# A change to a kernel

A Trainium2 kernel in raw Bass. Each change is traced through the code before it is run; then its result is given, and at the end why.

## The inputs

The reference program's inputs, by name, type and shape:

~~~text
x: float32 [128, 64, 128]
ctx_1024: float32 [128, 64, 128]
mask_BxSxS2_bf1: bool [128, 64, 64]
g_xattn: float32 [4]
g_ffn: float32 [4]
L0_xattn_Wq: float32 [128, 1024]
L0_xattn_Wk: float32 [128, 1024]
L0_xattn_Wv: float32 [128, 1024]
L0_xattn_Wo: float32 [1024, 128]
L0_ffn_W_sw: float32 [128, 8]
L0_ffn_b_sw: float32 [8]
L0_ffn_W1: float32 [8, 128, 512]
L0_ffn_b1: float32 [8, 512]
L0_ffn_W2: float32 [8, 512, 128]
L0_ffn_b2: float32 [8, 128]
L1_xattn_wq: float32 [128, 128]
L1_xattn_bq: float32 [128]
L1_xattn_wk: float32 [128, 128]
L1_xattn_bk: float32 [128]
L1_xattn_wv: float32 [128, 128]
L1_xattn_bv: float32 [128]
L1_xattn_wo: float32 [128, 128]
L1_xattn_bo: float32 [128]
L1_ffn_w1: float32 [512, 128]
L1_ffn_b1: float32 [512]
L1_ffn_w2: float32 [128, 512]
L1_ffn_b2: float32 [128]
L2_xattn_Wq: float32 [128, 128]
L2_xattn_bq: float32 [128]
L2_xattn_Wk: float32 [128, 128]
L2_xattn_bk: float32 [128]
L2_xattn_Wv: float32 [128, 128]
L2_xattn_bv: float32 [128]
L2_xattn_Wo: float32 [128, 128]
L2_xattn_bo: float32 [128]
L2_ffn_router_kernel_DE: float32 [128, 8]
L2_ffn_kernel_gating_EDF: float32 [8, 128, 256]
L2_ffn_kernel_up_EDF: float32 [8, 128, 256]
L2_ffn_kernel_down_EFD: float32 [8, 256, 128]
L3_xattn_Wq: float32 [128, 128]
L3_xattn_bq: float32 [128]
L3_xattn_Wk: float32 [128, 128]
L3_xattn_bk: float32 [128]
L3_xattn_Wv: float32 [128, 128]
L3_xattn_bv: float32 [128]
L3_xattn_Wo: float32 [128, 128]
L3_xattn_bo: float32 [128]
L3_ffn_Wg: float32 [128, 8]
L3_ffn_W1: float32 [8, 128, 512]
L3_ffn_b1: float32 [8, 512]
L3_ffn_W2: float32 [8, 512, 128]
L3_ffn_b2: float32 [8, 128]
~~~

## The kernel

This version passes the check below. Parts that the changes do not touch are left out, as marked.

~~~python
from contextlib import ExitStack
import numpy as np
import concourse.bass as bass
from concourse import mybir
P = 128
ALU = mybir.AluOpType
ACT = mybir.ActivationFunctionType
F32 = mybir.dt.float32
BF16 = mybir.dt.bfloat16
U8 = mybir.dt.uint8
I32 = mybir.dt.int32
U32 = mybir.dt.uint32
AX = mybir.AxisListType
BATCH, SEQ, D = 128, 64, 128
TOKENS = BATCH * SEQ
TILES = TOKENS // P
# ... lines 17 to 31 left out
C_IDENT, C_TRI, C_ONES, C_JMASK, C_ECOL, C_BLK, C_ITEM = 0, 128, 256, 384, 388, 396, 412
# ... lines 33 to 52 left out
class Step:
# ... lines 54 to 60 left out
    def item(self, s):
        return self.t - s if self.i is None else self.i * self.unroll + (self.t - s)
# ... lines 63 to 86 left out
class Phase:
# ... lines 88 to 98 left out
    def sb(self, name, shape, dt=F32):
        return self.ctx.enter_context(self.nc.sbuf_tensor(f"{self.name}_{name}", shape, dt))
    def ps(self, name, shape, dt=F32):
        return self.ctx.enter_context(self.nc.psum_tensor(f"{self.name}_{name}", shape, dt))
# ... lines 103 to 107 left out
def load_inputs(nc, g, t):
    with ExitStack() as ctx:
        ph = Phase(nc, ctx, "setup")
# ... lines 111 to 125 left out
        def _(dve):
# ... lines 127 to 131 left out
            nc.vector.tensor_copy(g.const_bf[:, :], g.const[:, 0:384]).then_inc(tanh_done, 1)
class Head:
    def __init__(self, ph, g, rows):
        self.g, self.rows = g, rows
# ... lines 136 to 139 left out
    def load(self, sp, t, s):
        for k in range(2):
            if t.live(s):
                wait(sp, self.terms_done, t.done(s + 2))
                first = k * TOKENS + t.item(s) * 2 * P
                sp.dma_start(self.got[:, t.par(s), k, :, :], self.rows[first:first + 2 * P].rearrange("(t p) d -> p t d", p=P)).then_inc(
# ... lines 146 to 148 left out
        tiles = slice(t.item(s) * 2, t.item(s) * 2 + 2)
# ... lines 150 to 160 left out
class Weigh:
    def __init__(self, ph, g, gate_col, tot=None):
# ... lines 163 to 171 left out
        self.expert, self.row, self.used = ph.sb("weigh_expert", [P, TOP2_TILES]), ph.sb("weigh_row", [P, TOP2_TILES]), ph.sb("weigh_used", [P, TOP2_TILES])
# ... lines 173 to 184 left out
    def vector(self, nc, dve, tail):
        T, E, V = TILES, EXPERTS, nc.vector
        dve.wait_ge(tail.put_done, TILES // BATCH_TILES)
# ... lines 188 to 256 left out
class Router:
    def __init__(self, ph, g, w, bias, kind, slots, tiles):
        self.g, self.w, self.bias, self.kind, self.slots, self.tiles = g, w, bias, kind, slots, tiles
# ... lines 260 to 271 left out
        self.chosen, self.before, self.of_batch = ph.sb("chosen", wide, BF16), ph.sb("before", [P, EXPERTS], BF16), ph.sb("of_batch", [P, EXPERTS])
# ... lines 273 to 300 left out
    def totals(self, nc, dve):
        nc.vector.tensor_reduce(self.of_batch[:, :], self.chosen[:, :, :].rearrange("p t e -> p e t"), AX.X, ALU.add).then_inc(
# ... lines 303 to 305 left out
    def scatter(self, nc, pool, t, s):
# ... lines 307 to 310 left out
        if t.live(out):
            if self.slots_clear and t.t == out:
                pool.wait_ge(*self.slots_clear)
            for tile in range(t.item(out) * k, t.item(out) * k + k):
                for c in range(self.ks):
# ... lines 316 to 318 left out
                    pool.indirect_dma_start(
                        self.slots, bass.IndirectOffsetOnAxis(ap=g.put[c][:, tile:tile + 1], axis=0), g.row[:, tile, self.sent_cols], None,
# ... lines 321 to 333 left out
    def count(self, nc, pe, t, s, bank):
        tri, ones = self.g.const_bf[:, C_TRI:C_TRI + P], self.g.const_bf[:, C_ONES:C_ONES + P]
# ... lines 336 to 340 left out
        return nc.tensor.matmul(bank[:, 0:n], ones, self.before[:, :].unsqueeze(1).broadcast_to([P, BATCH_TILES, EXPERTS]),
                         start=False, stop=True)
    def transpose(self, nc, pe, t, s, out):
        wait(pe, self.xn_done, t.done(s + 2))
        for tile in range(self.tiles):
            last = nc.tensor.transpose(out[:, P * tile:P * tile + P], self.g.xn[:, t.item(s + 2) * self.tiles + tile, :], self.g.const[:, C_IDENT:C_IDENT + P])
        return last
# ... lines 348 to 354 left out
    def read_scores(self, nc, t, s, bank):
        k = self.tiles
        return nc.vector.tensor_copy(self.g.logits[:, bass.ds(t.item(s + 3) * k, k), :],
# ... lines 358 to 360 left out
    def dve(self, nc, dve, t, s, updated, n_updated, read, n_read):
        g, k, V = self.g, self.tiles, nc.vector
# ... lines 363 to 366 left out
        def tiles(s):
            return bass.ds(t.item(s) * k - (BATCH_TILES - k), BATCH_TILES)
        def over(a):
            return a.unsqueeze(1).broadcast_to([P, BATCH_TILES, EXPERTS])
        def over_experts(a):
            return a.unsqueeze(2).broadcast_to([P, BATCH_TILES, EXPERTS])
# ... lines 373 to 375 left out
        if t.live(s):
            wait(dve, updated, n_updated)
            for tile in range(k):
                last = V.bn_stats(self.st[:, t.par(s), tile, :], g.x[:, bass.ds(t.item(s) * k + tile, 1), :])
            last.then_inc(self.part, 1)
        if batch4:
            link = self.chain(slotted, "slots")
            wait(dve, read, n_read)
            if self.kind == "top2":
                then(V.tensor_tensor(self.ranked[:, :, :], self.counts[:, :, :], over(self.base[:, :]), ALU.add), *link())
            for c in range(self.ks):
                src = self.ranked if self.kind == "top2" else self.counts
                then(V.tensor_tensor(self.cand[:, :, :], self.hot[c][:, :, :], src[:, :, :], ALU.mult), *link())
                then(V.tensor_reduce(self.rank[:, :], self.cand[:, :, :], AX.X, ALU.add), *link())
                if self.kind != "top2":
# ... lines 391 to 395 left out
        if batch3:
# ... lines 397 to 399 left out
            V.tensor_reduce(self.of_batch[:, :], self.chosen[:, :, :].rearrange("p t e -> p e t"), AX.X, ALU.add)
            if self.bias is not None:
                then(V.tensor_tensor(logits, logits, over(self.bias_s[:, :]), ALU.add), *link())
            for c in range(self.ks):
                src = self.rest[:, :, :] if c else logits
                then(V.tensor_reduce(self.topv[:, :], src, AX.X, ALU.max), *link())
# ... lines 406 to 409 left out
                then(V.tensor_reduce(self.best[:, :], self.cand[:, :, :], AX.X, ALU.max), *link())
# ... lines 411 to 427 left out
        if t.live(s + 1):
            wait(dve, self.rstd_done, n1)
            for tile in range(k):
                last = V.tensor_scalar(
                    g.xn[:, t.item(s + 1) * k + tile, :], g.x[:, t.item(s + 1) * k + tile, :],
# ... lines 433 to 435 left out
        at = [0]
# ... lines 437 to 442 left out
def attention_split(nc, g, name, gate_col, wq, bq, wk, bk, wv, bv, wo, bo, kind, mask=None, head=None, stream=None, router=None, weights=None, out=None):
    ITEMS = TILES // 2
    SCALE = float(1.0 / np.sqrt(np.float32(8)))
    HIDE = float(2.0 ** 100)
    folded, stable = kind == "masked", kind == "stable"
    STAT, NORM, TURN, PROJ = 1, 2, 3, 4
    SCORE, PROB, OUT, STREAM = (5, 6, 7, 8) if stable else (5, 7, 8, 9)
    SLOTS_QK, SLOTS_CTX = 4, 8
    LAST = STREAM + 1
    with ExitStack() as ctx:
        ph = Phase(nc, ctx, name)
# ... lines 454 to 470 left out
        k_m = None if stable else ph.sb("k_m", [P, SLOTS_QK, 4, 256])
        val = ph.sb("val", [P, 2, 2, 16, 2, 9])
        prob_t = ph.sb("prob_t", [P, 2, 4, 512])
        soft = ph.sb("soft", [P, 2, 4, 512]) if stable else None
        if not stable:
            top, rest = ph.sb("top", [P, 4, 8]), ph.sb("top_rest", [P, 4, 8])
            split, top_d = ph.sb("split", [P, 4, 4, 8], BF16), ph.sb("top_d", [P, 2, 8, P], BF16)
        recip, ctx_out = ph.sb("recip", [P, 2, 16]), ph.sb("ctx_out", [P, 2, 2, D])
        ctx_out_t = None if folded else ph.sb("ctx_out_t", [P, 2, 2, 2, 64])
        if mask is not None:
            mask_raw = ph.sb("mask_raw", [P, 2, TILES, 64], U8)
            hide = ph.sb("hide", [P, 2, TILES, 64], BF16)
        X, Z = ph.ps("X", [P, 4, 512]), ph.ps("Z", [P, 4, 512])
        if weigh:
            weigh.tot = X[:, 0, 0:EXPERTS]
        QK = X[:, 0, :] if stable else Z[:, 0, :]
        XV = X[:, 1, :] if stable else Z[:, 1, :]
        O = X[:, 2, :] if stable else Z[:, 2, :]
        TOP, RANKS = X[:, 0, 0:P], X[:, 3 if stable else 0, 256:384]
        TURNED = X[:, 0 if stable else 3 if folded else 2, :]
        OUT_BIAS_BANK = 3 if stable else 1
        WO = X[:, 1:3, 0:P] if folded else X[:, 3 if stable else 1, 0:256].rearrange("p (t d) -> p t d", t=2)
        (weights_in, cleared, widened, bias_filled, bias_copied, bias_chained, ready, hidden, stats_part, stats_done, eps_done, rstd_done, xn_done, xv_filled, xv_drained, qk_filled, q_ready, qk_drained,
         scored, s_filled, top_done, hi_done, rest_done, mid_done, split_done, top_filled, diag_done, p_filled, relu_done, plus_done, log_done, prob_done, joined,
         o_filled, recip_done, o_drained, turned_filled, turned_drained, wo_filled, wo_drained, ranks_filled, ranks_drained) = ph.sems(
            "weights_in cleared widened bias_filled bias_copied bias_chained ready hidden stats_part stats_done eps_done rstd_done xn_done xv_filled xv_drained qk_filled q_ready qk_drained "
# ... lines 497 to 503 left out
        ident = g.const[:, C_IDENT:C_IDENT + P]
        ones_bf = g.const_bf[0:3, C_ONES:C_ONES + P]
# ... lines 506 to 508 left out
        XV_BEATS, TURNED_FROM = ITEMS + PROB - TURN, T0 + 2 if folded else OUT
# ... lines 510 to 518 left out
        def _(sp):
            def tokens(a, s, t):
                return a[t.item(s) * 2 * P:t.item(s) * 2 * P + 2 * P].rearrange("(t p) d -> p t d", p=P)
            def step(t):
                if t.live(0) and x_in:
                    sp.dma_start(g.x[:, t.item(0) * 2:t.item(0) * 2 + 2, :], tokens(stream, 0, t)).then_inc(x_in[t.par(0, 8)], 16)
                if t.live(0) and head:
                    head.load(sp, t, 0)
                if t.live(2):
                    wait(sp, xv_filled, beats(t.t - 10 + PROB, TURN, XV_BEATS) if t.t >= 10 else 0)
                    slot = t.par(2, SLOTS_CTX)
                    sp.dma_start(ctx_t[:, slot, :], g.ctx_t[:, t.item(2) * 256:t.item(2) * 256 + 256]).then_inc(ctx_in[slot], 16)
# ... lines 531 to 537 left out
                if t.live(STREAM + 1) and out is not None:
                    wait(sp, wo_drained, t.done(STREAM + 1))
                    sp.dma_start(tokens(out, STREAM + 1, t), g.x[:, t.item(STREAM + 1) * 2:t.item(STREAM + 1) * 2 + 2, :]).then_inc(x_stored, 16)
            for t in range(2):
                step(Step(sp, ITEMS, t))
            sp.dma_start(wq_s[:, :], wq).then_inc(weights_in, 16)
            sp.dma_start(wk_s[:, :], wk).then_inc(weights_in, 16)
            sp.dma_start(wv_s[:, :], wv).then_inc(weights_in, 16)
            sp.dma_start(bq_s[:, :], bq).then_inc(weights_in, 16)
            sp.dma_start(bk_s[:, :], bk).then_inc(weights_in, 16)
            if folded:
                sp.dma_start(bias[:, 0, :], bv.partition_broadcast(3)).then_inc(weights_in, 16)
                sp.dma_start(bias[:, 1, :], bo.partition_broadcast(3)).then_inc(weights_in, 16)
                for h in range(2):
                    sp.dma_start(wo_s[64 * h:64 * h + 64, :, :], wo).then_inc(weights_in, 16)
                for h in range(2):
                    sp.dma_start(mask_raw[:, h, :, :], mask[h]).then_inc(weights_in, 16)
            else:
                sp.dma_start(bv_s[:, :], bv.unsqueeze(1)).then_inc(weights_in, 16)
                sp.dma_start(bo_s[:, :], bo.unsqueeze(0)).then_inc(weights_in, 16)
                sp.dma_start(wo_s[:, :], wo).then_inc(weights_in, 16)
            if tail:
                tail.load(sp)
            for t in range(2, ITEMS + STREAM + 1):
                step(Step(sp, ITEMS, t))
            if weigh:
                weigh.sync(sp)
            if out is not None:
                sp.wait_ge(x_stored, 16 * ITEMS)
        @block.gpsimd
        def _(pool):
            def step(t):
                if folded:
                    wait(pool, scored, t.done(SCORE))
# ... lines 572 to 581 left out
                if tail:
                    tail.root(nc, pool, t, T0 + 1)
                if head and t.live(1):
                    head.combine(nc, pool, t, 1)
                if stable:
                    wait(pool, o_filled, t.done(OUT))
                    tail.scatter(nc, pool, t, T0)
            def clear():
                nc.gpsimd.memset(q_m[:, :, :, :], 0.0).then_inc(cleared, 1)
                if folded:
                    pool.wait_ge(weights_in, LOADED)
                    nc.gpsimd.tensor_scalar(hide[:, 1, :, :], mask_raw[:, 1, :, :], HIDE, -HIDE, ALU.mult, ALU.add).then_inc(hidden, 1)
            for t in range(ITEMS + (T0 + tail.depth() if tail else NORM + 1) - 1):
                if t == 3:
                    clear()
                if t == 10:
                    ph.clear_old()
                step(Step(pool, ITEMS, t))
            if tail:
                tail.finish(pool, ITEMS)
        @block.vector
        def _(dve):
            V = nc.vector
            def prepare():
# ... lines 606 to 611 left out
                dve.wait_ge(weights_in, LOADED)
                V.tensor_scalar(bq_scaled[:, :], bq_s[:, :], SCALE, None, ALU.mult)
                V.tensor_tensor(bk_masked[:, :], g.const[:, C_JMASK:C_JMASK + 4], bk_s[:, :].broadcast_to([P, 4]), ALU.mult)
                if not folded:
                    V.tensor_copy(bv_three[:, :], bv_s[:, :].broadcast_to([P, 3])).then_inc(widened, 1)
                    dve.wait_ge(bias_filled, 1)
                    V.memset(bias[:, 0, :], 0.0)
                    V.tensor_copy(bias[:, 1, :], X[0:3, OUT_BIAS_BANK, 0:D]).then_inc(bias_copied, 1)
# ... lines 620 to 625 left out
                dve.wait_ge(bias_chained, 3)
                V.tensor_tensor(bias_part[:, 2, :, :], bias_rest[:, :, :], bias_part[:, 1, :, :], ALU.subtract).then_inc(bias_chained, 1)
                dve.wait_ge(bias_chained, 4)
                V.tensor_scalar(bias[:, :, :], bias_part[:, 0, :, :], g.const[0:3, C_IDENT:C_IDENT + 1], None, ALU.mult).then_inc(bias_chained, 1)
                dve.wait_ge(bias_chained, 5)
                V.scalar_tensor_tensor(bias_rest[:, :, :], bias_part[:, 1, :, :], g.const[0:3, C_IDENT + 1:C_IDENT + 2], bias[:, :, :],
                                       ALU.mult, ALU.add).then_inc(bias_chained, 1)
                dve.wait_ge(bias_chained, 6)
                V.scalar_tensor_tensor(bias_rows[:, :, :], bias_part[:, 2, :, :], g.const[0:3, C_IDENT + 2:C_IDENT + 3], bias_rest[:, :, :],
                                       ALU.mult, ALU.add).then_inc(ready, 1)
                if folded:
                    V.tensor_scalar(hide[:, 0, :, :], mask_raw[:, 0, :, :], HIDE, -HIDE, ALU.mult, ALU.add).then_inc(hidden, 1)
                if tail:
                    tail.prepare(nc, dve)
            def update(t):
                if t.live(STREAM):
                    wait(dve, wo_filled, t.done(STREAM))
                    xs = g.x[:, t.item(STREAM) * 2:t.item(STREAM) * 2 + 2, :]
                    V.scalar_tensor_tensor(xs, WO, g.gate[:, gate_col:gate_col + 1], xs,
                                           ALU.mult, ALU.add).then_inc(wo_drained, 1)
            def statistics(t):
                if t.live(STAT):
# ... lines 648 to 651 left out
                    for tile in range(2):
                        last = V.bn_stats(st[:, t.par(STAT), tile, :], g.x[:, t.item(STAT) * 2 + tile, :])
# ... lines 654 to 658 left out
            def normalise(t):
                wait(dve, rstd_done, t.done(NORM))
                if not t.live(PROB if stable else SCORE):
                    wait(dve, xv_filled, beats(t.t - 1, TURN, XV_BEATS))
                for tile in range(2):
                    last = V.tensor_scalar(xn[:, t.par(NORM), tile, :], g.x[:, t.item(NORM) * 2 + tile, :],
                                           mv[:, t.par(NORM), tile, 0:1], rstd[:, t.par(NORM), tile:tile + 1], ALU.subtract, ALU.mult)
                last.then_inc(xn_done, 1)
            def step(t):
                n = t.done(SCORE)
                if t.live(SCORE) and not stable:
                    wait(dve, s_filled, n)
                    V.tensor_reduce(top[:, :, :].rearrange("p r a -> p (r a)"), X[:, :, :].rearrange("p r (a k) -> p (r a) k", k=64),
                                    AX.X, ALU.max).then_inc(top_done, 1)
# ... lines 673 to 680 left out
                if t.live(PROB) and stable:
                    for r in range(4):
                        wait(dve, relu_done, 4 * t.done(PROB) - 3 + r)
                        V.tensor_scalar(prob_t[:, t.par(PROB), r, :], Z[:, r, :], 0.0, None, ALU.max).then_inc(plus_done, 1)
# ... lines 685 to 691 left out
                if t.live(OUT):
# ... lines 693 to 696 left out
                    V.tensor_tensor(ctx_out[:, t.par(OUT), :, :].rearrange("p b (h c) -> p b h c", c=8), o[:, :, :, 0:8],
                                    recip[:, :, :].unsqueeze(3).broadcast_to([P, 2, 16, 8]), ALU.mult).then_inc(o_drained, 1)
                if ranks(t):
                    if stable or not t.live(SCORE):
# ... lines 701 to 708 left out
                if t.live(SCORE) and not stable:
                    if not ranks(t):
                        wait(dve, top_filled, n)
                    V.tensor_tensor(top_d[:, t.par(SCORE), :, :], TOP.unsqueeze(1).broadcast_to([P, 8, P]),
                                    g.const[:, C_AMASK:C_AMASK + 8].unsqueeze(2).broadcast_to([P, 8, P]), ALU.mult).then_inc(diag_done, 1)
# ... lines 714 to 717 left out
                if t.live(PROB) and stable:
                    wait(dve, plus_done, 4 * t.done(PROB))
                    wait(dve, prob_done, t.done(PROB))
                    V.tensor_tensor(soft[:, t.par(PROB), :, :], soft[:, t.par(PROB), :, :], prob_t[:, t.par(PROB), :, :], ALU.add).then_inc(joined, 1)
# ... lines 722 to 735 left out
        def _(act):
            if stable:
                nc.scalar.preload_act_table_set("natural_log_exp_and_others")
            def step(t):
                n = t.done(PROB)
                if t.live(PROB):
                    for r in range(4):
                        if r == 0:
                            wait(act, p_filled, n)
                        if stable:
                            nc.scalar.activation(soft[:, t.par(PROB), r, :], Z[:, r, :], ACT.Relu, scale=-1.0).then_inc(relu_done, 1)
                        else:
                            nc.scalar.activation(prob_t[:, t.par(PROB), r, :], Z[:, r, :], ACT.Exp).then_inc(prob_done, 1)
# ... lines 749 to 758 left out
                if t.live(PROB) and stable:
                    sf = soft[:, t.par(PROB), :, :].rearrange("p r n -> p (r n)")
                    wait(act, relu_done, 4 * n)
                    nc.scalar.activation(sf, sf, ACT.Ln, bias=g.const[:, C_ONES:C_ONES + 1]).then_inc(log_done, 1)
                if t.live(TURN) or t.live(PROB):
# ... lines 764 to 766 left out
                    if t.live(PROB):
                        for b in range(2):
                            rows = slice(64 * b, 64 * b + 64)
                            last = nc.scalar.copy(val[rows, t.par(PROB), :, :, b, 0:8],
                                                  XV[rows, 256:512].rearrange("p (t h c) -> p t h c", t=2, c=8))
                    last.then_inc(xv_drained, 1)
                if t.live(PROB) and stable:
# ... lines 774 to 790 left out
        def _(pe):
            def bias_of_output():
                if not folded:
                    pe.wait_ge(weights_in, LOADED)
                    pe.wait_ge(widened, 1)
                    nc.tensor.matmul(X[0:3, OUT_BIAS_BANK, 0:D], bv_three[:, :], wo_s[:, :], start=True, stop=False)
                    nc.tensor.matmul(X[0:3, OUT_BIAS_BANK, 0:D], g.const[0:1, C_ONES:C_ONES + 3], bo_s[:, :], start=False, stop=True).then_inc(bias_filled, 1)
            def scores_read(t):
                if not stable:
                    wait(pe, top_done, t.done(SCORE))
            def bank_read(t, r):
                if stable:
# ... lines 803 to 808 stand in the diff
                    wait(pe, o_drained, t.done(OUT + 1))
                if t.live(PROB):
                    slot = t.par(PROB, SLOTS_QK)
                    wait(pe, q_masked[slot], 4 * reused(t, PROB, SLOTS_QK))
                    if stable:
                        wait(pe, plus_done, 4 * t.done(PROB + 1))
                    elif not t.live(OUT + 1):
                        wait(pe, diag_done, t.done(PROB))
                    if not stable:
                        for tile in range(2):
                            for b in range(2):
                                for r in range(4):
                                    rows = slice(32 * r, 32 * r + 32)
                                    nc.tensor.matmul(Z[64 * b:64 * b + 64, r, 256 * tile:256 * tile + 256], minus_ones[rows, :],
                                                     top_d[rows, t.par(PROB), 4 * tile:4 * tile + 4, 64 * b:64 * b + 64],
                                                     start=tile == 0, stop=False)
                    for tile in range(2):
                        for b in range(2):
                            for r in range(4):
                                rows = slice(32 * r, 32 * r + 32)
                                seq = slice(128 * tile + 64 * b, 128 * tile + 64 * b + 64)
                                last = nc.tensor.matmul(Z[64 * b:64 * b + 64, r, 256 * tile:256 * tile + 256], k_t[rows, slot, seq],
                                                        q_m[rows, slot, :, seq], start=stable and tile == 0, stop=tile == 1 and not folded)
                    if not folded:
                        last.then_inc(p_filled, 1)
                if t.live(SCORE) and not stable:
                    slot = t.par(SCORE, SLOTS_QK)
                    if t.live(STREAM + 1):
                        wait(pe, wo_drained, t.done(STREAM + 1))
                    else:
                        wait(pe, diag_done, t.done(SCORE + 1))
                    wait(pe, turned_drained, beats(t.t - 1, TURNED_FROM, TURNED_BEATS))
                    for tile in range(2):
                        for b in range(2):
                            for r in range(4):
                                rows = slice(32 * r, 32 * r + 32)
                                seq = slice(128 * tile + 64 * b, 128 * tile + 64 * b + 64)
                                last = nc.tensor.matmul(X[64 * b:64 * b + 64, r, 256 * tile:256 * tile + 256], q_t[rows, slot, seq],
                                                        k_m[rows, slot, :, seq], start=tile == 0, stop=tile == 1 and not folded)
                        if folded and tile == 0:
                            last.then_inc(scored, 1)
# ... lines 850 to 869 stand in the diff
                    if stable:
                        wait(pe, qk_drained, t.done(PROJ + 1))
                        wait(pe, turned_drained, beats(t.t - 1, TURNED_FROM, TURNED_BEATS))
                        wait(pe, xv_drained, beats(t.t - 1, TURN, XV_BEATS))
                    else:
                        bank_read(t, 0)
                    nc.tensor.matmul(QK[:, 256:512], wk_s[:, :], ctx_t[:, t.par(PROJ, SLOTS_CTX), :], start=True, stop=True)
                    nc.tensor.matmul(QK[:, 0:256], wq_s[:, :], xn_t[:, t.par(PROJ), :], start=True, stop=True).then_inc(qk_filled, 1)
                if stable:
                    stream_out(t)
                if t.live(TURN) or t.live(PROB):
# ... lines 881 to 888 left out
                    if t.live(PROB):
                        if folded:
                            nc.tensor.matmul(XV[:, 256:512], ones_bf, bias_rows[:, 0, :].unsqueeze(1).broadcast_to([3, 2, D]),
                                             start=True, stop=False)
                        for tile in range(2):
                            last = nc.tensor.matmul(XV[:, 256 + P * tile:256 + P * tile + P], ctx_t[:, t.par(PROB, SLOTS_CTX), P * tile:P * tile + P],
                                                    wv_s[:, :], start=not folded, stop=not folded or tile == 1)
                    last.then_inc(xv_filled, 1)
                if t.live(OUT):
                    if not stable and not t.live(PROB):
# ... lines 899 to 905 left out
                    term = soft if stable else prob_t
# ... lines 907 to 914 left out
                if ranks(t):
                    if stable:
                        wait(pe, wo_drained, t.done(STREAM))
                    if stable or not t.live(SCORE):
# ... lines 919 to 927 left out
                if t.live(SCORE) and not stable:
                    wait(pe, split_done, t.done(SCORE))
                    nc.tensor.matmul(TOP, split[:, :, :, :].rearrange("p r s a -> p (r s a)"), g.const_bf[:, C_IDENT:C_IDENT + P],
                                     start=True, stop=True).then_inc(top_filled, 1)
                if turns(t):
                    if not ranks(t) and (stable or not t.live(SCORE)):
# ... lines 934 to 943 left out
            def stream_out(t):
                if t.live(STREAM):
                    if not stable and t.live(SCORE):
# ... lines 947 to 953 left out
                    if folded:
                        for tile in range(2):
                            nc.tensor.matmul(WO[:, tile, :], ones_bf, bias_rows[:, 1, :], start=True, stop=False)
                        for c in range(2):
                            for b in range(2):
                                for tile in range(2):
                                    rows = slice(64 * tile, 64 * tile + 64)
                                    last = nc.tensor.matmul(WO[64 * b:64 * b + 64, tile, :], ctx_out[rows, t.par(STREAM), b, c:P:2],
                                                            wo_s[rows, c, :], start=False, stop=c == 1)
                    else:
                        nc.tensor.matmul(WO, ones_bf, bias_rows[:, 1, :].unsqueeze(1).broadcast_to([3, 2, D]), start=True, stop=False)
# ... lines 965 to 975 left out
def attention_wide(nc, g, t_in, router, dropped, later):
    ITEMS, DEPTH = TILES, 8
    SCALE = 1.0 / 8.0
    with ExitStack() as ctx:
        ph = Phase(nc, ctx, "l0")
# ... lines 981 to 991 left out
        prob_t = ph.sb("prob_t", [P, 8, P])
# ... lines 993 to 999 left out
        weights_in, ready, emptied, filled_first, filled_later, mix_done = ph.sems("weights_in ready emptied filled_first filled_later mix_done")
# ... lines 1001 to 1013 left out
        ident = g.const[:, C_IDENT:C_IDENT + P]
# ... lines 1015 to 1020 left out
        def _(sp):
            wo_v = t_in["L0_wo"].rearrange("(c p) d -> p c d", p=P)
            sp.dma_start(wq_s[:, :, :], t_in["L0_wq"].rearrange("d (c n) -> d c n", c=8)).then_inc(weights_in, 16)
            sp.dma_start(wk_s[:, :, :], t_in["L0_wk"].rearrange("d (c n) -> d c n", c=8)).then_inc(weights_in, 16)
            sp.dma_start(wv_s[:, :, :], t_in["L0_wv"]).then_inc(weights_in, 16)
            sp.dma_start(wo_s[:, 0, :, :], wo_v).then_inc(weights_in, 16)
            sp.dma_start(wo_s[0:64, 1, :, :], wo_v[64:128]).then_inc(weights_in, 16)
            sp.dma_start(wo_s[64:128, 1, :, :], wo_v[0:64]).then_inc(weights_in, 16)
            tail.load(sp)
            sp.wait_ge(emptied, 2)
            def step(t):
                if t.live(2):
                    wait(sp, filled["v1"], t.done(6))
                    sp.dma_start(ctx_t[:, t.par(2, 4), :], g.ctx_t[:, bass.ds(t.item(2) * P, P)]).then_inc(ctx_in[t.par(2, 4)], 16)
# ... lines 1035 to 1038 left out
                if t.live(11):
                    wait(sp, mix_done, t.done(11))
                    sp.dma_start(dropped[t.item(11) * P:t.item(11) * P + P], mixed[:, t.par(11), :]).then_inc(mix_stored[t.par(11)], 16)
# ... lines 1042 to 1046 left out
        def _(pool):
            def step(t):
                n0, n5 = t.done(0), t.done(5)
                if t.live(5):
                    wait(pool, recip_done, n5)
                    nc.gpsimd.tensor_tensor(prob[:, t.par(5, 4), :, :, :], prob[:, t.par(5, 4), :, :, :],
                                            recip[:, t.par(5), :, :].unsqueeze(3).broadcast_to([P, 8, 2, 64]), ALU.mult).then_inc(scaled, 1)
# ... lines 1054 to 1068 left out
        def _(dve):
# ... lines 1070 to 1072 left out
            dve.wait_ge(weights_in, 96)
            nc.vector.tensor_copy(top[:, 0, 0:2], g.const[:, 0:2]).then_inc(ready, 1)
            tail.prepare(nc, dve)
            def step(t):
# ... lines 1077 to 1081 left out
                if t.live(5):
                    wait(dve, prob_ready, n5)
                    nc.vector.tensor_reduce(total[:, :, :], prob[:, t.par(5, 4), :, :, :], AX.X, ALU.add).then_inc(total_done, 1)
                    wait(dve, total_done, n5)
                    nc.vector.reciprocal(recip[:, t.par(5), :, :], total[:, :, :]).then_inc(recip_done, 1)
                if t.live(4):
                    wait(dve, s_filled, n4)
                    nc.vector.tensor_reduce(top[:, :, :], S[:, :, :, :], AX.X, ALU.max).then_inc(top_done, 1)
                    wait(dve, top_done, n4)
                    nc.vector.tensor_tensor(prob[:, t.par(4, 4), :, :, :].rearrange("p h a k -> p a h k"), S[:, :, :, :],
                                            top[:, :, :].unsqueeze(3).broadcast_to([P, 2, 8, 64]), ALU.subtract).then_inc(s_drained, 1)
                if t.live(6):
                    wait(dve, o_filled, n6)
                    for b in range(2):
                        rows = slice(64 * (1 - b), 64 * (1 - b) + 64)
# ... lines 1097 to 1124 left out
                if t.live(0):
                    nc.vector.bn_stats(st[:, t.par(0), :], g.x[:, bass.ds(t.item(0), 1), :]).then_inc(stats_part, 1)
# ... lines 1127 to 1131 left out
        def _(act):
            def step(t):
# ... lines 1134 to 1148 left out
                if t.live(6):
                    wait(act, o_filled, n6)
                    for b in range(2):
                        rows = slice(64 * b, 64 * b + 64)
# ... lines 1153 to 1161 left out
        def _(pe):
            def step(t):
# ... lines 1164 to 1200 left out
                if t.live(4):
# ... lines 1202 to 1204 left out
                    for k in range(8):
                        for b in range(2):
                            for h in range(2):
                                rows = slice(64 * h, 64 * h + 64)
# ... lines 1209 to 1211 left out
                if t.live(6):
# ... lines 1213 to 1216 left out
                    for k in range(8):
                        for b in range(2):
                            for h in range(2):
                                rows, side = slice(64 * h, 64 * h + 64), 64 * (h ^ b)
# ... lines 1221 to 1249 left out
def experts(nc, g, name, slots, rows, w1, b1, w2, b2, kind, gate_col, last=False):
# ... lines 1251 to 1256 left out
    with ExitStack() as ctx:
        ph = Phase(nc, ctx, name)
# ... lines 1259 to 1270 left out
        X, Y, H = ph.ps("X", [P, 512]), ph.ps("Y", [P, 512]), ph.ps("H", [P, 4, 512])
# ... lines 1272 to 1326 left out
        def _(pool):
            def step(t):
                if t.live(4):
                    for k in range(SUB):
                        if k == 0:
                            wait(pool, y_drained, t.done(4))
                        pool.indirect_dma_start(rows, bass.IndirectOffsetOnAxis(ap=idx[:, t.par(4, XS), k:k + 1], axis=0),
                                                y[:, t.par(4), k, :], None, bounds_check=rows.shape[0] - 1, oob_is_err=False).then_inc(
# ... lines 1335 to 1341 left out
        def _(dve):
# ... lines 1343 to 1345 left out
            def step(t):
# ... lines 1347 to 1357 left out
                if t.live(3) and gated:
                    wait(dve, soft_ready, n3)
                    V.tensor_reduce(by[:, t.par(3), :], soft[:, t.par(3, XS), :, :], AX.X, ALU.add).then_inc(summed, 1)
# ... lines 1361 to 1376 left out
                if t.live(1):
                    wait(dve, xt_filled, n1)
                    V.tensor_copy(xs_t[:, t.par(1), :], X[:, :]).then_inc(xt_drained, 1)
# ... lines 1380 to 1390 left out
                    if gated:
                        wait(dve, shifted, t.done(2))
                        V.tensor_reduce(top[:, :], xs[:, b, :, LOGITS:LOGITS + EXPERTS], AX.X, ALU.max).then_inc(topped, 1)
                        wait(dve, topped, n1)
                        V.tensor_tensor(soft[:, b, :, :], xs[:, b, :, LOGITS:LOGITS + EXPERTS],
                                        top[:, :].unsqueeze(2).broadcast_to([P, SUB, EXPERTS]), ALU.subtract).then_inc(shifted, 1)
# ... lines 1397 to 1465 left out
def bitlinear_ffn(nc, g, t_in):
    ITEMS, DEPTH, RING = TILES // 2, 12, 8
    gate_col = 5
    with ExitStack() as ctx:
        ph = Phase(nc, ctx, "bit")
# ... lines 1471 to 1482 left out
        mult, deq = ph.sb("mult", [P, RING, 4]), ph.sb("deq", [P, RING, 4])
# ... lines 1484 to 1487 left out
        XT, H = ph.ps("XT", [P, 512]), ph.ps("H", [P, 2, FF])
        HT, Y, W = ph.ps("HT", [P, 8, P]), ph.ps("Y", [P, 512]), ph.ps("W", [P, 512])
# ... lines 1490 to 1496 left out
        V = nc.vector
# ... lines 1498 to 1503 left out
        def _(sp):
            sp.dma_start(w_raw[0][:, :], t_in["B_w1"]).then_inc(weights_in, 16)
            sp.dma_start(w_raw[1][:, :].rearrange("p (c d) -> p c d", c=4), t_in["B_w2"].rearrange("(c p) d -> p c d", p=P)).then_inc(
                weights_in, 16)
            sp.dma_start(b1_s[:, :], t_in["B_b1"].partition_broadcast(P)).then_inc(weights_in, 16)
            sp.dma_start(b2_s[:, :], t_in["B_b2"].partition_broadcast(P)).then_inc(weights_in, 16)
# ... lines 1510 to 1548 left out
        def _(dve):
# ... lines 1550 to 1562 left out
            dve.wait_ge(weights_in, 64)
            for n in range(2):
                last = V.tensor_reduce(w_sum[:, n:n + 1], w_raw[n][:, :], AX.X, ALU.add, apply_absolute_value=True)
# ... lines 1566 to 1578 left out
            def step(t):
                if t.live(8):
                    wait(dve, hid_done, t.done(8))
                    V.tensor_reduce(big[:, t.t % 4, 2:4], hid[:, t.par(8, 4), :, :], AX.X, ALU.max, apply_absolute_value=True).then_inc(h_big, 1)
                if t.live(2):
# ... lines 1584 to 1586 left out
                    for k in range(2):
                        last = V.tensor_scalar(xn[:, t.par(2, 4), k, :].unsqueeze(1), g.x[:, t.item(2) * 2 + k:t.item(2) * 2 + k + 1, :],
                                               mv[:, t.par(2, RING), k, 0:1], root[:, (t.t - 1) % RING, k:k + 1], ALU.subtract, ALU.mult)
                    last.then_inc(xn_done, 1)
                if t.live(0):
                    for k in range(2):
                        last = V.bn_stats(st[:, t.par(0), k, :], g.x[:, t.item(0) * 2 + k:t.item(0) * 2 + k + 1, :])
                    last.then_inc(stats_part, 1)
                if t.live(2):
                    wait(dve, xn_done, t.done(2))
                    V.tensor_reduce(big[:, (t.t + 1) % 4, 0:2], xn[:, t.par(2, 4), :, :], AX.X, ALU.max,
# ... lines 1598 to 1624 left out
                if t.live(11):
                    wait(dve, y_read, t.done(11))
                    xs = g.x[:, t.item(11) * 2:t.item(11) * 2 + 2, :]
# ... lines 1628 to 1663 left out
        def _(pe):
            pe.wait_ge(w_summed, 1)
            nc.tensor.matmul(W[:, 0:2], g.const[:, C_ONES:C_ONES + P], w_sum[:, :], start=True, stop=True).then_inc(w_totalled, 1)
            ident = g.const[:, C_IDENT:C_IDENT + P]
# ... lines 1668 to 1699 left out
def build(nc, t, out):
    with ExitStack() as ctx:
        g = G()
        g.row = ctx.enter_context(nc.sbuf_tensor("row", [P, TILES, ROW], F32))
        g.x, g.xn, g.logits = g.row[:, :, R_X:R_XN], g.row[:, :, R_XN:R_TOKEN], g.row[:, :, R_LOGITS:ROW]
        g.const = ctx.enter_context(nc.sbuf_tensor("const_table", [P, C_COLS], F32))
        g.const_bf = ctx.enter_context(nc.sbuf_tensor("const_bf", [P, 384], BF16))
# ... lines 1707 to 1711 left out
        def sb(name, shape, dt=F32):
            return ctx.enter_context(nc.sbuf_tensor(name, shape, dt))
        def dram(name, rows, width):
            return nc.dram_tensor(name, [rows, width], F32).ap()
        g.weight = [sb(f"weight{k}", [P, TILES]) for k in range(2)]
        g.put = [sb(f"put{k}", [P, TILES], U32) for k in range(2)]
# ... lines 1718 to 1728 left out
        attention_split(nc, g, "l2", 2, t["L2_wq"], t["L2_bq"], t["L2_wk"], t["L2_bk"], t["L2_wv"], t["L2_bv"],
                         t["L2_wo"], t["L2_bo"], "masked", t["mask"], router=(t["F2_wg"], None, "top2", g.slots), weights=6)
        experts(nc, g, "experts2", g.slots, rows2, t["F2_w1"], None, t["F2_w2"], None, "silu", 6)
        attention_split(nc, g, "l3", 3, t["L3_wq"], t["L3_bq"], t["L3_wk"], t["L3_bk"], t["L3_wv"], t["L3_bv"],
                         t["L3_wo"], t["L3_bo"], "stable", head=rows2, router=(t["F3_wg"], None, "gated", slots3), out=out)
        experts(nc, g, "experts3", slots3, out, t["F3_w1"], t["F3_b1"], t["F3_w2"], t["F3_b2"], "relu", 7, last=True)
def lay_out(a):
# ... lines 1736 to 1742 stand in the diff
    for n, p, tr in (("L1", "L1_xattn_w", True), ("L2", "L2_xattn_W", False), ("L3", "L3_xattn_W", True)):
        for m in "qkvo":
            w = a[p + m]
            w = w.T if tr else w
            rows = slice(None)
            if m in "qk":
                rows = np.arange(D).reshape(4, 4, 8).transpose(0, 2, 1).reshape(D)
                w = w[:, rows]
            o[f"{n}_w{m}"] = w
            b = a[f"{n}_xattn_b{m}"]
            o[f"{n}_b{m}"] = b if m in "vo" else b[rows, None]
# ... lines 1754 to 1757 left out
    for n in (0, 3):
        for m in ("W1", "b1", "W2", "b2"):
            o[f"F{n}_{m.lower()}"] = a[f"L{n}_ffn_{m}"]
        o[f"F{n}_b1"] = o[f"F{n}_b1"].reshape(EXPERTS, 4, P).transpose(0, 2, 1)
    o["F2_w1"] = np.concatenate([a["L2_ffn_kernel_gating_EDF"], a["L2_ffn_kernel_up_EDF"]], axis=2)
# ... lines 1763 to 1765 left out
    o["L2_wo"] = a["L2_xattn_Wo"].reshape(2, 64, D).transpose(1, 0, 2)
    return {k: np.ascontiguousarray(v) for k, v in o.items()}
def kernel(**inputs):
# ... lines 1769 to 1774 left out
    t = {k: nc.dram_tensor("in_" + k, v.shape, _mybir.dt.from_np(v.dtype), kind="ExternalInput").ap()
         for k, v in arrays.items()}
    out = nc.dram_tensor("out", [TOKENS, D], F32, kind="ExternalOutput").ap()
    build(nc, t, out)
    r = _run(nc, [{"in_" + k: v for k, v in arrays.items()}], core_ids=[0])
    return r.results[0]["out"].reshape(BATCH, SEQ, D)
~~~

## The check

Each version is built for the chip and then run in the instruction-level simulator with its race detector on. The run must end, and the outputs must be finite and agree with the reference within bounds. A version can fail by a data race, a semaphore race, a deadlock, NaN or inf, wrong values, a read of memory that it has not written, or a refusal by the build. The simulator fills memory that was never written with NaN and refuses most reads of bytes that still belong to an earlier tile. The race detector takes semaphore waits and drains, with what follows from them, as order. Queue order serves between TensorE's matmuls and transposes, except in the row-tile case below; on another engine it does not order a compute instruction's write after an earlier compute instruction's read, whatever the distance. It also counts as data races, when nothing orders them, two engines on one PSUM bank and 32-partition quadrant, reads included; two matmuls from different row tiles of one tiling mode into one bank and quadrant; and two Pool instructions in which different Q7 cores both read or both write the same 16 partitions, the cores being counted from each operand's start partition. A wait on an engine's compute instruction covers its earlier compute instructions. Most reads of SBUF or PSUM bytes last written under another tensor's name are refused, padding included.

## Change 1, to the kernel above

~~~diff
--- before.py
+++ after.py
@@ -803,6 +803,17 @@
                     wait(pe, plus_done, 4 * t.done(PROB) - 3 + r)
                 else:
                     wait(pe, prob_done, 4 * t.done(PROB) - 3 + r)
+            def hide_keys(scores, kind, item):
+                for r in range(4):
+                    for tile in range(2):
+                        for b in range(2):
+                            half = 64 * (b ^ tile)
+                            rows = slice(half, half + 64)
+                            last = nc.tensor.matmul(scores[64 * b:64 * b + 64, r ^ tile, 256 * tile:256 * tile + 256],
+                                                    g.const_bf[rows, C_IDENT + half:C_IDENT + half + 64],
+                                                    hide[rows, kind, 2 * item + tile, :].unsqueeze(1).broadcast_to([64, 4, 64]),
+                                                    start=False, stop=r % 2 == 1)
+                return last
             def step(t):
                 if not stable:
                     wait(pe, xv_drained, beats(t.t - 1, TURN, XV_BEATS))
@@ -850,20 +861,12 @@
                     if not folded:
                         last.then_inc(s_filled, 1)
                 if folded and t.live(PROB):
-                    for tile in range(2):
-                        for r in range(4):
-                            last = nc.tensor.matmul(Z[:, r, 256 * tile:256 * tile + 256], g.const_bf[:, C_IDENT:C_IDENT + P],
-                                                    hide[:, 1, 2 * t.item(PROB) + tile, :].unsqueeze(1).broadcast_to([P, 4, 64]),
-                                                    start=False, stop=tile == 1)
+                    last = hide_keys(Z, 1, t.item(PROB))
                     last.then_inc(p_filled, 1)
                 if folded and t.live(SCORE):
                     if t.t == SCORE:
                         pe.wait_ge(hidden, 2)
-                    for tile in range(2):
-                        for r in range(4):
-                            last = nc.tensor.matmul(X[:, r, 256 * tile:256 * tile + 256], g.const_bf[:, C_IDENT:C_IDENT + P],
-                                                    hide[:, 0, 2 * t.item(SCORE) + tile, :].unsqueeze(1).broadcast_to([P, 4, 64]),
-                                                    start=False, stop=tile == 1)
+                    last = hide_keys(X, 0, t.item(SCORE))
                     last.then_inc(s_filled, 1)
                 if t.live(PROJ):
                     wait(pe, ctx_in[t.par(PROJ, SLOTS_CTX)], reused(t, PROJ, SLOTS_CTX))
@@ -1736,7 +1739,9 @@
     o = {"x": a["x"].reshape(TOKENS, D), "ctx_t": a["ctx_1024"].reshape(TOKENS, D).T,
          "g_xattn": a["g_xattn"], "g_ffn": a["g_ffn"], "consts": constants()}
     m = a["mask_BxSxS2_bf1"].view(np.uint8)
-    o["mask"] = np.stack([x.reshape(TILES, P, SEQ).transpose(1, 0, 2) for x in (m, m.transpose(0, 2, 1))])
+    m = [x.reshape(TILES // 2, 2, 2, 64, SEQ) for x in (m, m.transpose(0, 2, 1))]
+    m = [np.stack([x[:, 0], x[:, 1, ::-1]], axis=1) for x in m]
+    o["mask"] = np.stack([x.reshape(TILES, P, SEQ).transpose(1, 0, 2) for x in m])
     def halves(w):
         r = w.reshape(w.shape[0], 8, 2, -1)
         return r.transpose(0, 2, 1, 3).reshape(w.shape[0], 2, -1)
~~~

### Trace

1. The diff, hunk by hunk.
   - Hunk 1 adds `hide_keys(scores, kind, item)`: 16 matmuls with K=64 and M=64. Each reads a 64-row half of `hide` and an identity block from `g.const_bf`, and writes bank `r ^ tile`, columns `256 * tile`, partitions `64 * b`.
   - Hunk 2 replaces two groups of eight K=128, M=128 matmuls, on `Z` (kind 1) and `X` (kind 0), with calls to it. `p_filled` and `s_filled` still rise once on `last`. `hidden` is still waited for at 2.
   - Hunk 3 changes the host array `mask`: in the second tile of each item the two batches swap halves. The shape is unchanged.

2. Host layout. `m` is 128 x 64 x 64 bytes. `x.reshape(TILES // 2, 2, 2, 64, SEQ)` is [32, 2, 2, 64, 64], with axes item, tile, batch in tile, row, key. `x[:, 1, ::-1]` has shape [32, 2, 64, 64] and reverses only the batch axis. The stack on axis 1 restores [32, 2, 2, 64, 64]. The reshape to [64, 128, 64] then puts tile 0 rows 0-63 as batch 0 and tile 1 rows 0-63 as batch 1. The transpose gives [128, 64, 64], as before, so the load `mask[h]` still fits `mask_raw[:, h, :, :]`.

3. Does the device read the right half? Tile 0, b=0: half 0, batch 0, out partitions 0-63. Tile 0, b=1: half 64, batch 1, out 64-127. Tile 1, b=0: `half = 64 * (0 ^ 1)` = 64, which holds batch 0 after the swap. Tile 1, b=1: half 0, which holds batch 1. The stationary block is rows half..half+63 and columns half..half+63, a 64x64 identity. The values match the old product, and the same transformation covers the transposed mask used by kind 0 or 1.

4. Operands. Both start at partition 0 or 64, lhsT and rhs share those rows, and both are bf16. The moving operand is [64, 4, 64], 256 columns, into 256 fp32 columns, 1 KiB of a 2 KiB bank. `const_bf` covers columns 0-383 and the identity is at 0-127. The shapes are legal, and there is no new storage.

5. Accumulation. The scores write bank r with `start=tile == 0`, so each bank and quadrant half is cleared once and both column halves have their bits set before `hide_keys` runs. All hide matmuls use `start=False` and add. Does the stop land last per bank? Bank 0 gets (r=0, tile 0) with stop False, then (r=1, tile 1) with stop True. Bank 1 gets (r=0, tile 1) False, then (r=1, tile 0) True. Banks 2 and 3 repeat this for r=2, 3. Each bank's last write carries the stop.

6. Semaphores. `hidden` reaches 2 from one Pool and one Vector increment; at t=5 `pe.wait_ge(hidden, 2)` stands before `hide_keys(X, 0, 0)`. The `Z` call first runs at PROB=7, later on the same queue. `scored` still sits on the last tile-0 score matmul. The increment on `last` (r=3, tile=1, b=1) is the final matmul, and a wait on it covers the earlier ones. Counts are unchanged.

7. Row tiles. The old hide matmuls used all 128 rows, so no two row tiles existed. The new ones use 64-row tiles at 0 and 64. By hand for r=0 and r=1:
   - #1 (0,0,0): rows 0, bank 0, partitions 0-63.
   - #2 (0,0,1): rows 64, bank 0, partitions 64-127.
   - #3 (0,1,0): rows 64, bank 1, partitions 0-63, columns 256-511.
   - #4 (0,1,1): rows 0, bank 1, partitions 64-127.
   - #5 (1,0,0): rows 0, bank 1, partitions 0-63, columns 0-255.
   - #6 (1,0,1): rows 64, bank 1, partitions 64-127.
   - #7 (1,1,0): rows 64, bank 0, partitions 0-63.
   - #8 (1,1,1): rows 0, bank 0, partitions 64-127.

8. Do two row tiles meet in one bank and quadrant? #3 and #5 both write bank 1, partitions 0-63, from row tiles 64 and 0. #4 and #6 do so on partitions 64-127, and #1 with #7 and #2 with #8 do so in bank 0. All are 64x64 tiles, one tiling mode. The Trainium skill's PSUM page says different row tiles may not access the same bank at the same time, that software must synchronise them, and that disjoint columns still collide.

9. Does anything order #3 before #5? No wait, drain or semaphore stands inside the loops; only #4 lies between them. #5 uses array tile (0,0), last occupied by #1, whereas #3 sits in (64,0). So #5 may start once #1 is through, while #3 still streams its 256 columns. The TensorE page does say that matmuls start and end in program order, but that forbids reordering, not overlap: it describes starts about 4 ns apart across tiles. The check withholds queue order across row tiles as well. The `r ^ tile` rotation separates banks only within each group of four.

10. A middle trip and the last: r=2 and r=3 give the same pattern in banks 2 and 3, for every item from 0 to 31 and for both `X` and `Z`. Nothing in it depends on the data.

11. Neighbours. The score matmuls use `rows = slice(32 * r, 32 * r + 32)` into bank r, one row tile per bank and of another tiling mode, so they are not a pair of one mode with the 64-row ones. The folded output projection writes `WO[..., tile, :]` from rows `64 * tile`, again one 64-row tile per bank; between those and the hide writes into X banks 1 and 2, waits such as `wait(pe, wo_drained, t.done(STREAM + 1))` stand. The Z call's neighbour `QK` uses 128 rows. The finding stays within `hide_keys`.

12. Weighing. Layout, values, flags, counts and operands hold. The unsynchronised writes of row tiles 0 and 64 into one bank and quadrant occur on every schedule, first in X bank 1 at t=5 of the masked attention, l2. The forecast is a data race reported there, as a PSUM conflict between TensorE matmuls; values would otherwise agree.

Verdict before the run: it fails with a data race (chance of passing: 7 in 100).

### Result

The version failed with a data race.

~~~text
PsumBankConflict: PSUM bank conflict (core 0): PE WRITE(l2_X) and the earlier PE WRITE(l2_X) both use PSUM bank 1, partitions 0-31, and nothing orders them: the earlier instruction is PE instruction #11172 and engine PE is only synchronized with PE instructions through #11153. PSUM collision: two Tensor Engine matmuls from different row tiles (stationary operands at SBUF partitions 64 and 0, tiling mode 64x64) write the same PSUM bank quadrant (partitions 0-63 and 0-63) without ordering. The PE array runs different row tiles of one tiling mode concurrently; on trn2 this is NRT error 1004 (PSUM_COLLISION) at 4 or more fp32 columns per matmul and silently wrong sums at 1-2 columns.
Prior Instruction I-25990 :  PE Matmult out=[dt.float32@l2_X_set+768:[[2048, 64], [1, 256]]] in=[dt.bfloat16@l2_hide_set+524352:[[8192, 64], [0, 4], [1, 64]], dt.bfloat16@const_bf_set+24640:[[384, 64], [1, 64]]] start_tensor_calc=False stop_tensor_calc=False tile_size=(64, 64) tile_position=(64, 0) 
Current Instruction I-25992 :  PE Matmult out=[dt.float32@l2_X_set+512:[[2048, 64], [1, 256]]] in=[dt.bfloat16@l2_hide_set:[[8192, 64], [0, 4], [1, 64]], dt.bfloat16@const_bf_set:[[384, 64], [1, 64]]] start_tensor_calc=False stop_tensor_calc=True tile_size=(64, 64) tile_position=(0, 0) 
~~~

## Trying a fix

Steps 8 and 9 found this: I-25990 is #3 (l2_X+768, tile position (64, 0)) and I-25992 is #5 (+512, (0, 0)), both in bank 1. `half` must not depend on `tile`, so the host swap must go too; no added wait is needed.

~~~diff
--- before.py
+++ after.py
@@ -808,5 +808,5 @@
                     for tile in range(2):
                         for b in range(2):
-                            half = 64 * (b ^ tile)
+                            half = 64 * b
                             rows = slice(half, half + 64)
                             last = nc.tensor.matmul(scores[64 * b:64 * b + 64, r ^ tile, 256 * tile:256 * tile + 256],
@@ -1740,6 +1740,5 @@
          "g_xattn": a["g_xattn"], "g_ffn": a["g_ffn"], "consts": constants()}
     m = a["mask_BxSxS2_bf1"].view(np.uint8)
-    m = [x.reshape(TILES // 2, 2, 2, 64, SEQ) for x in (m, m.transpose(0, 2, 1))]
-    m = [np.stack([x[:, 0], x[:, 1, ::-1]], axis=1) for x in m]
+    m = (m, m.transpose(0, 2, 1))
     o["mask"] = np.stack([x.reshape(TILES, P, SEQ).transpose(1, 0, 2) for x in m])
     def halves(w):
~~~

Partitions `64 * b` of every bank of `X` and `Z` now receive hide matmuls from row tile `64 * b` alone, so queue order serves. The 64-row matmuls and the bank rotation stay. Without the swap, batch b of both tiles lies in rows `64 * b`, so the values agree. No count or storage changes. The remaining risk is a conflict that the first one hid, such as with `WO` or with unprinted matmuls into Z, where only likely waits give order. Chance of passing: 90 in 100.

The patched version passed the check.

The run confirms the cause and, in the simulator (no chip run), shows no hidden conflict at `WO` or in `Z`. The patch cures the fault and adds no wait. It gives up the host swap and array tiles (64, 0) and (0, 64). "`half` must not depend on `tile`" is too strong: a semaphore wait between the two passes would also give order. The forecast's "likely waits" guessed at left-out lines. No other printed place needs mending.

## Why change 1 failed

Queue order does not separate two row tiles of one tiling mode in one PSUM bank and quadrant, even at disjoint columns; the message and the Trainium skill's PSUM page give that rule. The earlier kernel's hide matmuls used all 128 rows, so there were no two row tiles among them. The fault is real on a chip: the PSUM page reports measured error 1004 at 4 or more columns, and these matmuls have 256.

The trace in hindsight. The forecast was right. Steps 7 to 9 decided it and hold: the hand listing contains the reported pair, and step 9 rightly put one matmul between the two. Step 5 is wrong about `Z`: `start=tile == 0` stands there on the `minus_ones` matmuls, and the score matmuls have `start=stable and tile == 0`, which is False in this kind. Its conclusion holds, because the `minus_ones` matmuls clear each bank and set the bits of both column halves before `hide_keys` runs. Step 12's "values would otherwise agree" stays not run for this version; the patched version's pass shows agreement for the layout without the swap. Step 11's ordering of the output projection against the hide writes rests partly on left-out lines, but the patched version's run reported no conflict there.

To carry over. Where matmuls use row tiles, list for every PSUM bank and quadrant which row tiles write it, across loop iterations too; give each bank and quadrant a single row tile, or order two of one tiling mode with a semaphore wait or a drain, even at disjoint columns.
